# A change to a kernel

A Trainium2 kernel in raw Bass. Each change is traced through the code before it is run; then its result is given, and at the end why.

## The inputs

From the reference program:

~~~python
kernel_name = 'mk_xattn_ffn_d4_seqx_r8_3784f4'
~~~

The reference program's inputs, by name, type and shape:

~~~text
x: float32 [8, 256, 128]
ctx_1024: float32 [8, 512, 128]
fside_BxS2_0: float32 [8, 512]
mask_Bx1xSxS2_ik0: int32 [8, 1, 256, 512]
mask_BxS2_bf1: bool [8, 512]
L0_ffn_router_w: float32 [16, 128]
L0_ffn_router_b: float32 [16]
L0_ffn_w1: float32 [512, 128]
L0_ffn_b1: float32 [512]
L0_ffn_w2: float32 [128, 512]
L0_ffn_b2: float32 [128]
L1_xattn_Wv: float32 [128, 128]
L1_xattn_Wk: float32 [128, 128]
L1_xattn_Wq: float32 [128, 128]
L1_xattn_Wo: float32 [128, 128]
L1_xattn_bo: float32 [128]
L1_ffn_norm1_w: float32 [128]
L1_ffn_w1: float32 [512, 128]
L1_ffn_act_scale: float32 [1]
L1_ffn_act_bias: float32 [1]
L1_ffn_norm2_w: float32 [512]
L1_ffn_w2: float32 [128, 512]
L2_xattn_Wq: float32 [1024, 128]
L2_xattn_Wkv: float32 [2048, 128]
L2_xattn_Wout: float32 [128, 1024]
L2_xattn_b_out: float32 [128]
L2_ffn_wqkv: float32 [2, 128, 1536]
L2_ffn_q_scale: float32 [2, 64]
L2_ffn_k_scale: float32 [2, 64]
L2_ffn_wo: float32 [2, 512, 128]
L2_ffn_ln_g: float32 [2, 128]
L2_ffn_ln_b: float32 [2, 128]
L2_ffn_w1: float32 [2, 128, 682]
L2_ffn_b1: float32 [2, 682]
L2_ffn_w2: float32 [2, 341, 128]
L2_ffn_b2: float32 [2, 128]
L3_xattn_wq: float32 [128, 128]
L3_xattn_bq: float32 [128]
L3_xattn_wk: float32 [128, 128]
L3_xattn_bk: float32 [128]
L3_xattn_wv: float32 [128, 128]
L3_xattn_bv: float32 [128]
L3_xattn_wo: float32 [128, 128]
L3_xattn_bo: float32 [128]
L3_ffn_clip_x: float32 [1]
L3_ffn_clip_down: float32 [1]
L3_ffn_w_gate: float32 [352, 128]
L3_ffn_w_up: float32 [352, 128]
L3_ffn_w_down: float32 [128, 352]
~~~

## The kernel

This version passes the check below. Parts that the changes do not touch are left out, as marked.

~~~python
import numpy as np
import concourse.bass as bass
from concourse import mybir
from contextlib import ExitStack
F32 = mybir.dt.float32
BF16 = mybir.dt.bfloat16
I32 = mybir.dt.int32
U8 = mybir.dt.uint8
ACT = mybir.ActivationFunctionType
ALU = mybir.AluOpType
AX = mybir.AxisListType
P = 128
B = 8
D = 128
S = 256
KV = 512
TPB = S // P
CPB = KV // P
NT = B * TPB
PAIRS = B // 2
AHEAD = 2
HEADS = 16
LN_EPS = 1e-5
MAGIC = 12582912.0
class Signal:
    def __init__(self, nc, ctx, name):
        self.sem = ctx.enter_context(nc.semaphore(name))
        self.before = 0
    def after(self, n):
        return self.sem, n + self.before
class Ring:
# ... lines 32 to 54 left out
    def close(self, tail=0):
        total, size = self.lead + self.per * B + tail, len(self.banks)
        for n in range(size):
            for s in (self.filled[n], self.drained[n]):
                s.before += (total + size - 1 - n) // size
class Machine:
    def __init__(self, nc, ctx, dram):
        self.nc, self.dram = nc, dram
        self.signals = []
        def sig(name):
            self.signals.append(Signal(nc, ctx, name))
            return self.signals[-1]
# ... lines 67 to 74 left out
        self.normed = sig("normed")
# ... lines 76 to 116 left out
        self.zeroed = sig("zeroed")
        self.h_moved = sig("h_moved")
        self.s_filled = [sig("s_filled_even"), sig("s_filled_odd")]
        self.s_drained = [sig("s_drained_even"), sig("s_drained_odd")]
        self.st_filled = sig("st_filled")
# ... lines 122 to 128 stand in the diff
        self.first_keys_ones = sig("first_keys_ones")
        self.first_keys_filled = sig("first_keys_filled")
        self.first_keys_copied = sig("first_keys_copied")
        self.first_keys_step = sig("first_keys_step")
        self.first_keys_split = sig("first_keys_split")
# ... lines 134 to 145 stand in the diff
        self.bias_split = sig("bias_split")
        self.max_split = sig("max_split")
# ... lines 148 to 150 left out
        self.stack_landed = [sig(f"stack{n}_landed") for n in range(3)]
# ... lines 152 to 163 left out
CONSTS = [("minus_half", 64), ("ident", P), ("spread4", 4 * P), ("spread2", 8 * P),
          ("ones", P), ("band", 3 * P), ("shift", P), ("last", P),
# ... lines 166 to 168 left out
def load_constants(m, ctx):
# ... lines 170 to 197 left out
    for s in m.signals:
        s.before += {m.loaded: 32, m.tables_loaded: 0}.get(s, 2)
# ... lines 200 to 205 left out
class Norm:
# ... lines 207 to 229 left out
    def scale(self, dve, b, u, src):
        m = self.m
        for w, js in enumerate(self.halves):
            dve.wait_ge(*m.row_rstd.after(2 * b + w + 1))
            for j in js:
                dve.tensor_scalar(self.xn[u][:, j, :], src(j), self.mv[:, j, 0:1], self.rs[:, j:j + 1],
                                  ALU.subtract, ALU.mult).then_inc(m.normed.sem, 1)
# ... lines 237 to 242 left out
    def close(self, steps):
        m, t = self.m, self.tiles
        for s, n in ((m.row_stats, t), (m.row_moments, t), (m.var_eps, 2), (m.row_rstd, 2), (m.normed, t)):
            s.before += n * steps
def l0_cross_attention(m):
    nc, d, x, k = m.nc, m.dram, m.x, m.consts
    with ExitStack() as ctx:
        sb = lambda name, shape, dt=F32: sbuf(m, ctx, f"{name}_l0x", shape, dt)
# ... lines 251 to 260 left out
        first = lambda f: (0, 0, f - ring.lead)
# ... lines 262 to 264 left out
        with nc.Block() as block:
# ... lines 266 to 276 left out
            def _(pool):
                pool.memset(xnT[:, B * S:], 0.0).then_inc(m.zeroed.sem, 1)
# ... lines 279 to 305 left out
            def _(act):
# ... lines 307 to 311 left out
                act.wait_ge(*m.zeroed.after(1))
# ... lines 313 to 356 left out
        for s, n in ((m.streamed[0], 32 * (PAIRS + 1)), (m.streamed[1], 32 * PAIRS), (m.zeroed, 1), (m.h_moved, B + 2),
                     (m.scores_ready, NT + TPB), (m.max_ready, NT + TPB), (m.probs_ready, NT + TPB), (m.turned, NT),
                     (m.turned_copied, NT), (m.sums_inverted, B), (m.pv_done, B), (m.pv_copied, B)):
            s.before += n
def turn_all(m, pe, act, ring, first, src, dst, at0=0):
    for f in range(NT // 4):
        at = first(at0 + f)
        if pe is not None:
            pe.wait_ge(*m.normed.after(4 * f + 4))
# ... lines 366 to 372 left out
def l0_block_ffn(m):
# ... lines 374 to 380 left out
    with ExitStack() as ctx:
        sb = lambda name, shape, dt=F32: sbuf(m, ctx, f"{name}_l0f", shape, dt)
# ... lines 383 to 398 left out
        first = lambda f: (0, 0, f - ring.lead)
# ... lines 400 to 402 left out
        with nc.Block() as block:
# ... lines 404 to 415 left out
            def _(pool):
                pool.memset(chosenT[:], 0.0).then_inc(m.zeroed.sem, 1)
# ... lines 418 to 420 left out
            def _(dve):
# ... lines 422 to 426 left out
                dve.tensor_tensor(logits[:, :, 0:NB], ring.bank(*at[1:])[:, 0:NT * NB].rearrange("p (t n) -> p t n", n=NB),
                                  router_b[:].unsqueeze(1).to_broadcast([P, NT, NB]), ALU.add)\
# ... lines 429 to 457 left out
            def _(act):
# ... lines 459 to 466 left out
                act.wait_ge(*m.zeroed.after(1))
# ... lines 468 to 526 left out
        for s, n in ((m.loaded, 16 * (5 + HC)), (m.step, 2 * NT + 2), (m.zeroed, 1), (m.mask_ready, 1), (m.pv_done, STEPS), (m.pv_copied, STEPS),
                     (m.turned, STEPS), (m.x_updated, STEPS)):
            s.before += n
def head_attention(m, tag, hd, wq, wk, wv, wo, bo, bq=None, bk=None, bv=None, mask=None, key_mask=None, key_bias=None):
    nc, d, x, k = m.nc, m.dram, m.x, m.consts
    small = hd == D // HEADS
    G = 4 if small else 2
    NG = HEADS // G
    W = P // G
    NK = 1 if small else NG
    VW = HEADS * W
    VF = 1 if small else CPB * VW // 512
    UNITS = HEADS * TPB
# ... lines 540 to 542 left out
    masked = key_bias is None
# ... lines 544 to 548 left out
    K = Q + (0 if small else HEADS * S // 512)
# ... lines 550 to 552 left out
    after = {LAST: 2, SUMS: 3, OUT: 13} if small else {LAST: 1, SUMS: 2, OUT: 9}
# ... lines 554 to 561 left out
    assert max(after[f] for f in range(Q, V)) < UNITS - DEEP and max(after[f] for f in range(GROUP)) < UNITS - 1
    with ExitStack() as ctx:
        norm = Norm(m, ctx, NT, tag, buffers=1)
        sb = lambda name, shape, dt=F32: sbuf(m, ctx, f"{name}_{tag}", shape, dt)
# ... lines 566 to 571 left out
        q = [sb(f"q{u}", [P, HEADS, S], BF16 if small else F32) for u in range(2)]
        v = [sb(f"v{u}", [P, CPB, VW]) for u in range(2)]
        nmax = sb("nmax", [P, 2, UNITS])
        sums = sb("sums", [P, 2, TPB, HEADS])
        inv = sb("inv", [P, TPB * HEADS])
        inv_rest, nothing = sb("inv_rest", [P, TPB * HEADS]), sb("nothing", [P, TPB * HEADS])
        inv_parts = sb("inv_parts", [P, TPB, 3, HEADS], BF16)
# ... lines 579 to 584 left out
        if small:
            PAIR = HEADS // 2
            kT = [sb(f"kT{u}", [P, PAIR, KV], BF16) for u in range(2)]
# ... lines 588 to 593 left out
            first_zeros += [kT[0][:], zero[:], q[0][:]]
            later_zeros += [kT[1][:], q[1][:]]
            zeros += [q_all[:, B * S:]]
            STACK = [(0, 0, 0), (8, 0, 1), (16, 1, 0), (24, 1, 1), (48, 0, 2), (56, 2, 0)]
            NSTACK = 4 * len(STACK)
        else:
            wqk = sb("wqk", [P, HEADS, D])
# ... lines 601 to 626 left out
        if not small:
            folds = s_ps + t_ps
            QUART = HEADS // 4
# ... lines 630 to 637 left out
        first = lambda f: (0, 0, f - ring.lead)
# ... lines 639 to 644 left out
        with nc.Block() as block:
            @block.sync
            def _(sp):
# ... lines 648 to 657 left out
                def stream_bias(b, u):
                    sp.dma_start(bias_b[u][:], key_bias[0, bass.ds(b * KV, KV)].partition_broadcast(P)).then_inc(m.bias_moved[u].sem, 16)
                for u in range(2):
                    stream(u, u)
                    if key_bias is not None:
                        stream_bias(u, u)
                loads = [(wv_s[:], wv), (bo_s[:], bo)]
                if not small:
                    loads.append((wo_s[:], wo.rearrange("(g p) n -> p g n", p=P)))
                if key_mask is not None:
                    loads.append((key_u8[:, 0:B * KV], key_mask[0].partition_broadcast(P)))
                for dst, src in loads:
                    sp.dma_start(dst, src).then_inc(m.loaded.sem, 16)
                n = len(loads)
                if small:
                    sp.wait_ge(*m.zeroed.after(NPADDED))
# ... lines 674 to 683 left out
                def stack(i, u):
                    b = 2 * i + u + 1
                    sp.wait_ge(*m.parts_split.after(2 * b + 1))
                    for w in range(2):
                        for row, _, of_k in STACK:
                            sp.dma_start(kT[1 - u][64 * w + row:64 * w + row + hd, :, :], parts[64 * w:64 * w + 64, of_k, 0:KV])\
                                .then_inc(m.stacked[1 - u].sem, 16)
                    if isinstance(i, int):
                        sp.wait_ge(*m.zeroed.after(NFIRST))
                    sp.wait_ge(*m.parts_split.after(2 * b + 2))
                    for w in range(2):
                        for row, of_q, _ in STACK:
                            sp.dma_start(q[1 - u][64 * w + row:64 * w + row + hd, w:HEADS:2, :],
                                         parts[64 * w:64 * w + 64, of_q, KV:KV + S]).then_inc(m.stacked[1 - u].sem, 16)
                if small:
                    sp.wait_ge(*m.zeroed.after(NK0))
                    stack(-1, 1)
                    sp.wait_ge(*m.zeroed.after(NFIRST + NLATER))
                with sp.Fori(0, PAIRS) as i:
                    for u in range(2):
# ... lines 704 to 710 left out
                        if key_bias is not None:
                            sp.wait_ge(*m.max_ready.after(UNITS * (2 * i + u + 1)))
                            stream_bias(2 * i + u + AHEAD, u)
                for u in range(2):
                    sp.wait_ge(*m.streamed[u].after(per_load * (PAIRS + 1)))
                    if key_bias is not None:
# ... lines 717 to 720 left out
            def _(pool):
                for t in padded + first_zeros[:1]:
                    pool.memset(t, 0.0).then_inc(m.zeroed.sem, 1)
# ... lines 724 to 738 left out
                def split_inv(b):
                    part = lambda r: inv_parts[:, :, r, :]
                    heads = lambda t: t[:].rearrange("p (t h) -> p t h", h=HEADS)
# ... lines 742 to 749 left out
                if small:
                    pool.memset(first_zeros[1], 0.0).then_inc(m.zeroed.sem, 1)
                    pool.wait_ge(*m.zeroed.after(NK0))
                    pool.wait_ge(*ring.empty(*prepared(K)))
                    split(-1, 1, 0)
                    pool.memset(first_zeros[2], 0.0).then_inc(m.zeroed.sem, 1)
                    pool.wait_ge(*m.zeroed.after(NFIRST))
# ... lines 757 to 759 left out
                for t in later_zeros:
                    pool.memset(t, 0.0).then_inc(m.zeroed.sem, 1)
                pool.wait_ge(*m.zeroed.after(NFIRST + NLATER))
# ... lines 763 to 774 left out
            def _(dve):
# ... lines 776 to 824 left out
                def convert_mask(i, u):
# ... lines 826 to 829 left out
                    else:
                        of = key_u8[:, bass.ds(b * KV, KV)].unsqueeze(1)
# ... lines 832 to 875 left out
            def _(act):
                def drain(i, u, f, at, unused=False):
# ... lines 878 to 885 left out
                    if f == SUMS:
                        act.wait_ge(*ring.full(*at))
                        act.activation(invT[0:3 * HEADS, :], ring.bank(*at[1:])[0:3 * HEADS, 0:S], ACT.Copy).then_inc(ring.drains(*at[1:]), 1)
# ... lines 889 to 953 left out
            def _(pe):
                def fold_bias():
                    pe.wait_ge(*m.loaded.after(16 * NLOAD))
                    pe.matmul(t_ps[0][0:1, 0:D], k["ones"][0:1, 0:1], bo_s[:], start=True, stop=False)
# ... lines 958 to 975 left out
                def fill(i, u, f, at, unused=False):
# ... lines 977 to 982 left out
                    if f == SUMS:
                        pe.wait_ge(*m.inv_split.after(b + 1))
                        pe.wait_ge(*ring.free(*at))
                        for j in range(TPB):
                            ins = pe.matmul(bank[0:3 * HEADS, j * P:(j + 1) * P], inv_parts[:, j].rearrange("p r h -> p (r h)"), k["ident_bf"],
# ... lines 988 to 996 left out
                    elif f == OUT:
                        pe.wait_ge(*ring.free(*at))
                        pe.wait_ge(*ring.empty(at[0], at[1], at[2] + (order.index(OUT - 1) - order.index(OUT) if i is not PAIRS else -1)))
                        for j in range(TPB):
                            out = bank[:, j * D:(j + 1) * D]
                            pe.matmul(out, k["ones"][0:1, :], bo_s[:], start=True, stop=False)
# ... lines 1003 to 1024 left out
                def scores(i, u, n):
# ... lines 1026 to 1029 left out
                    pe.matmul(out, q[u][:, h, j * P:(j + 1) * P], kT[u][:, h // 2, :] if small else ctxT[u][:], start=True, stop=True)\
# ... lines 1031 to 1040 left out
                for f in range(TURNS):
                    at = first(T0 + f)
                    pe.wait_ge(*m.normed.after(4 * f + 4))
# ... lines 1044 to 1066 left out
                pe.wait_ge(*m.zeroed.after(NFIRST + NLATER))
# ... lines 1068 to 1100 left out
        for s, n in ((m.loaded, 16 * NLOAD), (m.step, NSTEP), (m.ready_made, 1), (m.qk_loaded, 16 * NQK),
                     (m.zeroed, NFIRST + NLATER), (m.streamed[0], per_load * (PAIRS + 1)),
# ... lines 1103 to 1110 left out
            s.before += n
# ... lines 1112 to 1119 left out
class FirstKeys:
    STACK = [(0, 0, 0), (8, 0, 1), (16, 1, 0), (24, 1, 1), (32, 0, 2), (40, 2, 0)]
    def __init__(self, m, tag):
        self.held = ExitStack()
        sb = lambda name, shape, dt=F32: sbuf(m, self.held, f"{name}_{tag}_first", shape, dt)
        self.m = m
        self.wk, self.bk, self.ctxT = sb("wk", [P, P]), sb("bk", [P, 1]), sb("ctxT", [P, 2 * KV])
        self.k_all, self.rest, self.zero = sb("k_all", [P, 2, KV]), sb("rest", [P, KV + S]), sb("zero", [P, KV])
        self.parts = sb("parts", [P, 3, KV + S], BF16)
# ... lines 1129 to 1140 stand in the diff
        sp.dma_start(self.ctxT[:], m.dram["ctxT"][:, 0:2 * KV]).then_inc(m.first_keys_loaded.sem, 16)
        if self.b is not None:
            sp.dma_start(self.bk[:], self.b.rearrange("o (p n) -> (o p) n", n=1)).then_inc(m.first_keys_loaded.sem, 16)
        if self.key_bias is not None:
            sp.dma_start(self.kb[:], self.key_bias).then_inc(m.first_bias_loaded.sem, 16)
# ... lines 1146 to 1152 stand in the diff
                    sp.dma_start(self.kT[b][64 * w + row:64 * w + row + HD, :, :], self.parts[64 * w:64 * w + 64, of_k, 0:KV])\
                        .then_inc(m.first_keys_landed.sem, 16)
            if self.key_bias is not None:
                if b == 0:
                    sp.wait_ge(*m.first_bias_moved.after(16))
                for w in range(2):
                    sp.dma_start(self.kT[b][64 * w + 48:64 * w + 51, :, :],
                                 self.kb_rows[3 * b:3 * b + 3, :].unsqueeze(1).to_broadcast([3, HEADS // 2, KV]))\
                        .then_inc(m.first_keys_landed.sem, 16)
    def tensor(self, pe, banks):
        m = self.m
        pe.wait_ge(*m.first_keys_loaded.after(self.loads))
        for b in range(2):
            pe.matmul(banks[b], self.wk[:], self.ctxT[:, b * KV:(b + 1) * KV], start=True, stop=True).then_inc(m.first_keys_filled.sem, 1)
    def scalar(self, act, banks):
        m = self.m
        if self.b is not None:
            act.wait_ge(*m.first_keys_loaded.after(self.loads))
# ... lines 1171 to 1174 left out
            else:
                act.activation(self.k_all[:, b, :], banks[b], ACT.Identity, bias=self.bk[:, 0:1]).then_inc(m.first_keys_copied.sem, 1)
# ... lines 1177 to 1184 stand in the diff
            pool.wait_ge(*m.first_bias_loaded.after(16))
            split_parts(pool, m.first_keys_step, 0, self.kb[:], lambda r: self.kb_parts[:, r, :], self.kb_rest[:], self.zero[0:B, :],
                        m.first_bias_split)
            at = 3
        for b in range(2):
            pool.wait_ge(*m.first_keys_copied.after(b + 1))
            if b:
                pool.wait_ge(*self.landed[0])
            split_parts(pool, m.first_keys_step, at + 3 * b, self.k_all[:, b, :], lambda r: self.parts[:, r, 0:KV], self.rest[:, 0:KV],
# ... lines 1194 to 1200 stand in the diff
def pair_attention(m, tag, wq, wk, wv, wo, bo, bq=None, bk=None, bv=None, mask=None, mask_t=None, key_bias=None):
    nc, d, x, k = m.nc, m.dram, m.x, m.consts
    HD, PP = D // HEADS, HEADS // 2
    T = B * PP
    LEAD = 7
    NST, NV = 3, 2
    biased, masked = key_bias is not None, mask is not None
    MASKED = -1e20
    first = m.first_keys
    STACK = first.STACK
    R1 = 48 + (3 if biased else 0)
    R2 = R1 + 3
    STACKED = 16 * (4 * len(STACK) + (2 if biased else 0))
# ... lines 1214 to 1229 left out
    with ExitStack() as ctx:
        sb = lambda name, shape, dt=F32: sbuf(m, ctx, f"{name}_{tag}", shape, dt)
# ... lines 1232 to 1239 left out
        kT = first.kT + [sb("kT2", [P, PP, KV], BF16)]
        q = [sb(f"q{u}", [P, PP, S], BF16) for u in range(NST)]
        bo_all = sb("bo_all", [P, D])
        v = [sb(f"v{u}", [P, CPB, HEADS * 32]) for u in range(NV)]
# ... lines 1244 to 1250 left out
        inv = sb("inv", [P, TPB, HEADS])
# ... lines 1252 to 1259 left out
        if biased:
# ... lines 1261 to 1269 left out
        CTX_PARTS = [range(2, 3), range(3, 5), range(5, B)]
        ctx_landed = lambda b: [m.ctx_landed[n].after(16) for n, part in enumerate(CTX_PARTS) if b in part][0]
# ... lines 1272 to 1278 stand in the diff
        def split_q(eng, step, at):
            split(eng, step, at, q_all[:], lambda r: parts[:, r, KV:], rest[:, KV:], zero[:, 0:S], m.q_split)
        with nc.Block() as block:
            @block.sync
            def _(sp):
# ... lines 1284 to 1291 left out
                    sp.dma_start(maskT_i[b % 2][:], mask_t[b * KV:(b + 1) * KV, :].rearrange("(c p) t -> p c t", p=P))\
                        .then_inc(m.mask_t_landed[b % 2].sem, 16)
# ... lines 1294 to 1302 stand in the diff
                            .then_inc(m.stack_landed[b % NST].sem, 16)
                    if biased:
                        sp.dma_start(kT[b % NST][64 * w + 48:64 * w + 51, :, :],
                                     kb_rows[3 * b:3 * b + 3, :].unsqueeze(1).to_broadcast([3, PP, KV]))\
                            .then_inc(m.stack_landed[b % NST].sem, 16)
# ... lines 1308 to 1318 stand in the diff
                    for w in range(2):
                        sp.dma_start(q[b % NST][64 * w + R1:64 * w + R2, 4 * half:4 * half + 4, :], mT[n % 2][12 * w:12 * w + 12, :])\
# ... lines 1321 to 1326 left out
                for dst, src in ((wo_s, wo), (bo_s, bo)):
                    sp.dma_start(dst[:], src).then_inc(m.loaded.sem, 16)
# ... lines 1329 to 1336 stand in the diff
                load_ctx(0)
# ... lines 1338 to 1348 stand in the diff
                    if masked:
                        sp.wait_ge(*m.mask_ready.after(b - 1))
# ... lines 1351 to 1367 left out
            def _(pool):
# ... lines 1369 to 1373 left out
                def convert_mask(b):
                    pool.wait_ge(*landed(m.mask_landed, b, 16))
                    if b >= 2:
                        for n in range(2):
                            pool.wait_ge(*m.s_drained[n].after(2 * PP * (b - 1)))
                    pool.tensor_scalar(mask_b[b % 2][:], mask_i[b % 2][:], 0.0, MASKED, ALU.is_equal, ALU.mult).then_inc(m.mask_ready.sem, 1)
                def convert_mask_t(b):
                    pool.wait_ge(*landed(m.mask_t_landed, b, 16))
                    if b >= 2:
                        pool.wait_ge(*m.st_filled.after(2 * PP * (b - 1)))
                    pool.tensor_scalar(maskT_b[b % 2][:], maskT_i[b % 2][:], 0.0, MASKED, ALU.is_equal, ALU.mult)\
                        .then_inc(m.mask_t_ready.sem, 1)
                def split_keys(b):
                    pool.wait_ge(*is_drained(K, b, 0))
                    pool.wait_ge(*stack_landed(b - 1))
                    if b == 2:
                        pool.wait_ge(*first.landed[1])
                    split_k(pool, m.pool_step, 6 * (b - 2) + 3)
                def split_queries(b):
                    pool.wait_ge(*is_drained(Q, b, 0))
                    if b == 1:
                        pool.wait_ge(*stack_landed(0))
                    split_q(pool, m.pool_step, 6 * (b - 1))
                def add_bias(b):
                    pool.wait_ge(*m.normed.after(TPB * (b + 1)))
                    if b == 0:
                        pool.wait_ge(*m.bo_spread.after(1))
                    rows = x[:, TPB * b:TPB * (b + 1), :]
                    pool.tensor_tensor(rows, rows, bo_all[:].unsqueeze(1).to_broadcast([P, TPB, D]), ALU.add).then_inc(m.bias_added.sem, 1)
# ... lines 1403 to 1411 left out
                power(0, 1, 1)
                power(1, 2, 2)
# ... lines 1414 to 1421 stand in the diff
                for u in range(NV):
                    pool.memset(v[u][:].rearrange("p c (h w) -> p (c h) w", w=32)[:, :, HD:HD + 1], 1.0).then_inc(m.zeroed.sem, 1)
                power(2, B, 3)
# ... lines 1425 to 1433 stand in the diff
                        order.append((8 * b - 18, split_keys, (b,)))
                        order.append((8 * b - 15.1, split_queries, (b,)))
# ... lines 1436 to 1442 left out
            def _(dve):
# ... lines 1444 to 1451 left out
                def scale(b):
# ... lines 1453 to 1455 left out
                    for j in range(TPB):
                        dve.tensor_scalar(xn[b % 2][:, j, :], x[:, TPB * b + j, :], mv[:, b, j, 0:1], rs[:, b, j:j + 1],
                                          ALU.subtract, ALU.mult).then_inc(m.normed.sem, 1)
                def maximum(t, j, w):
                    b, p = divmod(t, PP)
# ... lines 1461 to 1472 left out
                def normalise(b, j):
# ... lines 1474 to 1477 left out
                    dve.tensor_tensor(on[:, j, :].rearrange("p (h e) -> p h e", e=HD), heads[:, :, 0:HD],
                                      inv[:, j, :].unsqueeze(2).to_broadcast([P, HEADS, HD]), ALU.mult).then_inc(m.misc_drained.sem, 1)
                def add_output(b):
                    dve.wait_ge(*is_filled(OUT, b, 0))
                    dve.wait_ge(*m.bias_added.after(b + 1))
# ... lines 1483 to 1490 stand in the diff
                if bq is not None:
                    dve.tensor_scalar(bq_s[:], bq_s[:], SC, None, ALU.mult).then_inc(m.ready_made.sem, 1)
# ... lines 1493 to 1495 left out
                if bv is not None:
                    dve.wait_ge(*m.loaded.after(NLOAD))
                    dve.tensor_scalar(bv_all[:], k["ones"], bv_s[:, 0:1], None, ALU.mult).then_inc(m.ready_made.sem, 1)
# ... lines 1499 to 1513 left out
            def _(act):
# ... lines 1515 to 1526 left out
                def drain(job, b, half):
# ... lines 1528 to 1546 left out
                    if job == V:
                        if b >= NV:
                            act.wait_ge(*m.pv_done.after(4 * (b - NV + 1)))
                        else:
                            act.wait_ge(*m.zeroed.after(2 * NV))
                        act.activation(v[b % NV][:].rearrange("p c (h w) -> p (c h) w", w=32)[:, :, 0:HD],
                                       misc[:].rearrange("p (n e) -> p n e", e=HD), ACT.Copy).then_inc(drained, 1)
                    if job == MX:
                        n = 2 * b + half
                        if n >= 2:
                            act.wait_ge(*landed(m.max_moved, n - 2, 32))
                        act.activation(mT[n % 2][:], misc[0:24, 0:S], ACT.Copy).then_inc(drained, 1)
                    if job == ONT:
                        act.activation(onT[:], misc[:, 0:S], ACT.Copy).then_inc(drained, 1)
# ... lines 1561 to 1568 stand in the diff
                act.activation(bo_all[:], misc[:, 0:D], ACT.Copy).then_inc(m.bo_spread.sem, 1)
                for t in range(-LEAD, LAST_SLOT + 1):
                    for j in range(2):
                        before = t - 1 + j
                        if 0 <= before < T:
                            exponential(before, 1 - j)
# ... lines 1575 to 1580 left out
            def _(pe):
                def fill(job, b, half):
# ... lines 1583 to 1585 left out
                    if (job, b) == (XT, 1):
                        pe.wait_ge(*m.bo_spread.after(1))
                    if job == XT:
                        pe.wait_ge(*m.normed.after(TPB * (b + 1)))
# ... lines 1590 to 1619 left out
                def transposed_scores(t, j):
                    b, p = divmod(t, PP)
# ... lines 1622 to 1629 left out
                    if j == 0 and p % 4 == 0:
                        pe.wait_ge(*landed(m.max_moved, 2 * b + p // 4, 32))
                    for e in range(2):
                        c = 2 * j + e
                        for w in range(2):
                            rows = slice(64 * w, 64 * w + R2)
                            ins = pe.matmul(st_ps[j][:, w, e * S:(e + 1) * S], kT[b % NST][rows, p, c * P:(c + 1) * P], q[b % NST][rows, p, :],
                                            start=not masked, stop=not masked or e == 1)
                    ins.then_inc(m.st_filled.sem, 1)
                def scores(t, j):
                    b, p = divmod(t, PP)
                    if p == 0 and j == 0:
                        pe.wait_ge(*stack_landed(b))
                        if b < 2:
                            pe.wait_ge(*first.landed[b])
                    for w in range(2):
                        if 2 * t + j >= 1:
                            pe.wait_ge(*m.s_drained[w].after(2 * t + j))
                        rows = slice(64 * w, 64 * w + R1)
                        pe.matmul(s_ps[w][:], q[b % NST][rows, p, j * P:(j + 1) * P], kT[b % NST][rows, p, :], start=True, stop=True)\
                            .then_inc(m.s_filled[w].sem, 1)
                def outputs(group, c):
# ... lines 1652 to 1658 left out
                    for hh in range(4):
                        ins = pe.matmul(pv_ps[32 * hh:32 * hh + 32, 0:S], v[b % NV][:, c, (4 * g + hh) * 32:(4 * g + hh + 1) * 32],
# ... lines 1661 to 1667 left out
                if bv is None:
                    pe.matmul(misc[:, 0:D], k["ones"][0:1, :], bo_s[:], start=True, stop=True).then_inc(m.bo_turned.sem, 1)
                else:
                    pe.wait_ge(*m.ready_made.after(2))
                    pe.matmul(misc[:, 0:D], k["ones"][0:1, :], bo_s[:], start=True, stop=False)
                    pe.matmul(misc[:, 0:D], bv_all[:], wo_s[:], start=False, stop=True).then_inc(m.bo_turned.sem, 1)
                for t in range(-LEAD, LAST_SLOT + 1):
                    for j in range(2):
# ... lines 1676 to 1679 left out
                        if t >= 2 and (t - 2) // 2 < T // 2:
                            outputs((t - 2) // 2, 2 * (t % 2) + j)
# ... lines 1682 to 1689 stand in the diff
                     (m.s_filled[0], 2 * T), (m.s_filled[1], 2 * T), (m.s_drained[0], 2 * T), (m.s_drained[1], 2 * T),
                     (m.st_filled, 2 * T), (m.exp_done, 2 * T), (m.pv_done, T // 2), (m.pv_copied, T // 2),
                     (m.misc_filled, len(jobs)), (m.misc_drained, len(jobs)),
                     (m.sums_inverted, NT), (m.ready_made, 2 if bq is not None else 0)):
            s.before += n
# ... lines 1695 to 1701 stand in the diff
    first.held.close()
def l1_cross_attention(m):
# ... lines 1704 to 1710 left out
def l3_cross_attention(m):
    d = m.dram
    pair_attention(m, "l3x", d["L3_xattn_wq"], d["L3_xattn_wk"], d["L3_xattn_wv"], d["L3_xattn_wo"], d["L3_xattn_bo"],
                   bq=d["L3_xattn_bq"], bk=d["L3_xattn_bk"], bv=d["L3_xattn_bv"], key_bias=d["time_bias"])
def l1_bit_ffn(m):
# ... lines 1716 to 1721 left out
    with ExitStack() as ctx:
        sb = lambda name, shape, dt=F32: sbuf(m, ctx, f"{name}_l1f", shape, dt)
# ... lines 1724 to 1750 left out
        with nc.Block() as block:
# ... lines 1752 to 1772 left out
            def _(dve):
# ... lines 1774 to 1789 left out
                def quantise(s, n, at, tiles, rows, src, weight, r, dst, summed, width):
                    dve.tensor_tensor(r[:, rows, :], src[:, rows, :], weight[:].unsqueeze(1).to_broadcast([P, tiles, width]), ALU.mult)\
# ... lines 1792 to 1816 left out
                dve.wait_ge(*m.normed.after(NT))
# ... lines 1818 to 1835 left out
            def _(act):
                for j in range(NT):
                    act.wait_ge(*m.normed.after(j + 1))
# ... lines 1839 to 1870 left out
            def _(pe):
                pe.wait_ge(*m.ready_made.after(1))
                pe.matmul(w_ps[:], k["ones"], wsum[:], start=True, stop=True).then_inc(m.max_spread.sem, 1)
# ... lines 1874 to 1908 left out
        for s, n in ((m.loaded, 96), (m.ready_made, 2), (m.max_spread, 1), (m.step, SETUP + 6 + NT + ROW_STEPS * STEPS),
# ... lines 1910 to 1913 left out
            s.before += n
# ... lines 1915 to 1930 left out
def local_attention(m, layer):
    nc, d, x, k = m.nc, m.dram, m.x, m.consts
    NH, HD = 8, 64
    INNER = NH * HD
    NG = NH // 2
# ... lines 1936 to 1947 left out
    after = {QK: 1, QK + 1: 1, QK + 2: 2, QK + 3: 2, LAST: 1, SUMS: 2, TURN: 1, TURN + 1: 3, TURN + 2: 3, TURN + 3: 4, SPREAD: 5,
             SPREAD + 1: 5, V: 4, V + 1: 6, OUT: 6}
# ... lines 1950 to 1956 left out
    with ExitStack() as ctx:
        sb = lambda name, shape, dt=F32: sbuf(m, ctx, f"{name}_l2a{layer}", shape, dt)
# ... lines 1959 to 1971 left out
        kT = [sb(f"kT{u}", [P, NG, S]) for u in range(2)]
# ... lines 1973 to 1976 left out
        inv_parts = sb("inv_parts", [P, TPB, 3, HEADS], BF16)
# ... lines 1978 to 1986 left out
        first = lambda f: (0, 0, f - ring.lead)
# ... lines 1988 to 1993 left out
        def other_half(eng, j, w):
            for hf in range(2):
                to, of = slice(32 * hf, 32 * hf + 32), slice(32 - 32 * hf, 64 - 32 * hf)
                eng.tensor_tensor(other[:, j, w, :, to], qk[:, j, w, :, of], tb[:, w, j, to].unsqueeze(1).to_broadcast([P, NH, 32]),
                                  ALU.mult).then_inc(m.rotated.sem, 1)
        with nc.Block() as block:
# ... lines 2000 to 2008 left out
            def _(pool):
                zeros = [hT[:, B * S:], o[1][:], nothing[:], inv_parts[:], invT[:]] + [t[:] for t in q]
                for t in zeros:
                    pool.memset(t, 0.0).then_inc(m.zeroed.sem, 1)
                pool.memset(sums[:, 1], 1.0).then_inc(m.zeroed.sem, 1)
                pool.wait_ge(*m.ready_made.after(6))
                pool.sem_inc(m.passed.sem, 1)
                pool.wait_ge(*m.zeroed.after(8))
# ... lines 2017 to 2053 left out
            def _(dve):
                shift_tokens(m, None, dve, None, ring, first, hb)
                dve.wait_ge(*m.loaded.after(64))
                for w, (a, bb) in enumerate((("rot_qa", "rot_qb"), ("rot_ka", "rot_kb"))):
                    sc = lambda lo, n: scales[:, w, lo:lo + n].unsqueeze(1).to_broadcast([P, TPB, n])
# ... lines 2059 to 2066 left out
                dve.wait_ge(*m.zeroed.after(8))
# ... lines 2068 to 2074 left out
                def own_part(b, j, at):
# ... lines 2076 to 2080 left out
                    dve.tensor_tensor(own[:, j], qk[:, j], ta[:, :, j, :].unsqueeze(2).to_broadcast([P, 2, NH, HD]), ALU.mult)\
                        .then_inc(m.step.sem, 1)
                def normalise(b, j):
# ... lines 2084 to 2094 left out
                    dve.tensor_tensor(heads, heads, rn[:, j * 2 * NH:(j + 1) * 2 * NH].unsqueeze(2).to_broadcast([P, 2 * NH, HD]),
                                      ALU.mult).then_inc(m.normed.sem, 1)
# ... lines 2097 to 2162 left out
            def _(act):
# ... lines 2164 to 2168 left out
                def drain(i, u, f, at, unused=False):
# ... lines 2170 to 2184 left out
                    if TURN <= f < V and (f - TURN) % 2:
                        j = (f - TURN) // 2
                        act.wait_ge(*ring.full(*at))
                        act.activation(kT[1 - u][:, :, j * P:(j + 1) * P], ring.bank(*at[1:])[:].rearrange("p (g t) -> p g t", t=P), ACT.Copy)\
# ... lines 2189 to 2192 left out
                    if f == SUMS:
                        act.wait_ge(*ring.full(*at))
                        act.activation(invT[0:3 * HEADS, :], ring.bank(*at[1:])[0:3 * HEADS, 0:S], ACT.Copy).then_inc(ring.drains(*at[1:]), 1)
# ... lines 2196 to 2203 left out
                act.wait_ge(*m.zeroed.after(8))
# ... lines 2205 to 2242 left out
            def _(pe):
# ... lines 2244 to 2256 left out
                pe.wait_ge(*m.zeroed.after(8))
                def fill(i, u, f, at, prepares=None, unused=False):
# ... lines 2259 to 2271 left out
                    elif f < V:
                        j, w = divmod(f - TURN, 2)
                        pe.wait_ge(*m.normed.after(TPB * (b + 1) + j + 1))
# ... lines 2275 to 2283 left out
                    elif f == SUMS:
                        pe.wait_ge(*m.inv_split.after(b + 1))
                        pe.wait_ge(*ring.free(*at))
                        for j in range(TPB):
                            ins = pe.matmul(bank[0:3 * HEADS, j * P:(j + 1) * P], inv_parts[:, j].rearrange("p r h -> p (r h)"), k["ident_bf"],
# ... lines 2289 to 2317 left out
                def scores(i, u, n):
                    out = s_ps[n % DEEP]
                    pe.matmul(out[:, 0:P], q[u][:, n, 0:P], kT[u][:, n // 2, 0:P], start=True, stop=True)
                    pe.matmul(out[:, P:BAND], q[u][:, n, P:S], kT[u][:, n // 2, :], start=True, stop=True)\
# ... lines 2322 to 2355 left out
        for s, n in ((m.loaded, 64), (m.ready_made, 8), (m.step, CHAIN * B), (m.inv_step, 3 * (B + 1)),
                     (m.inv_split, B + 1), (m.unshifted, 1), (m.zeroed, 8), (m.h_moved, B + 1),
                     (m.h_squared, TPB * B), (m.rotated, 4 * TPB * B), (m.squares_ready, TPB * B), (m.powers_ready, TPB * B),
                     (m.normed, TPB * B), (m.scores_ready, NH * B), (m.max_ready, TPB * NH * B),
                     (m.probs_ready, TPB * NH * B), (m.turned, NH * B), (m.turned_copied, NH * B), (m.sums_inverted, B + 1)):
            s.before += n
def gelu_ffn(m, layer):
# ... lines 2363 to 2371 left out
    with ExitStack() as ctx:
        sb = lambda name, shape, dt=F32: sbuf(m, ctx, f"{name}_l2f{layer}", shape, dt)
# ... lines 2374 to 2390 left out
        first = lambda f: (0, 0, f - ring.lead)
        assert PAIRS == NB
        with nc.Block() as block:
            @block.sync
            def _(sp):
                loads = [(w1[:], d["L2_ffn_w1"][layer]), (b2[:], d["L2_ffn_b2"][layer].rearrange("(p o) -> p o", o=1)),
                         (lg[:], d["L2_ffn_ln_g"][layer].rearrange("(p o) -> p o", o=1)),
                         (lb[:], d["L2_ffn_ln_b"][layer].rearrange("(p o) -> p o", o=1))]
                for c, r in enumerate(ROWS):
                    loads.append((w2[0:r, c, :], d["L2_ffn_w2"][layer, c * P:c * P + r, :]))
                    for w in range(2):
                        lo = w * HID + c * P
                        loads.append((b1[0:r, w, c:c + 1], d["L2_ffn_b1"][layer, lo:lo + r].rearrange("(p o) -> p o", o=1)))
                assert len(loads) == NLOAD
                for dst, src in loads:
# ... lines 2406 to 2459 left out
            def _(pe):
                shift_tokens(m, pe, None, None, ring, first, hb)
                for f in range(TURNS):
                    at = first(SHIFTS + f)
                    pe.wait_ge(*m.normed.after(4 * f + 4))
# ... lines 2465 to 2499 left out
        for s, n in ((m.loaded, 16 * NLOAD), (m.unshifted, 1), (m.pv_done, NB), (m.pv_copied, NB), (m.turned, NB), (m.x_updated, NB)):
            s.before += n
def l2_local_transformer(m):
    nc, x = m.nc, m.x
    m.first_keys = FirstKeys(m, "l3x")
    with ExitStack() as ctx:
        norm = Norm(m, ctx, NT, "l2t", buffers=1, dummies=TPB)
        y, m.y_padded = norm.xn[0], norm.padded[0]
        with nc.Block() as block:
# ... lines 2509 to 2512 left out
            def _(dve):
                norm.vector(dve, 0, 0, lambda j: x[:, j, :])
                dve.memset(m.y_padded[:, 0:TPB, :], 0.0).then_inc(m.zeroed.sem, 1)
                dve.wait_ge(*m.normed.after(NT))
                dve.wait_ge(*m.zeroed.after(1))
        m.zeroed.before += 1
# ... lines 2519 to 2529 left out
        m.step.before += 1
def l3_quantised_ffn(m):
    nc, d, x, k = m.nc, m.dram, m.x, m.consts
    I = 352
# ... lines 2534 to 2539 left out
    with ExitStack() as ctx:
        sb = lambda name, shape, dt=F32: sbuf(m, ctx, f"{name}_l3f", shape, dt)
# ... lines 2542 to 2548 left out
        clips, sig = sb("clips", [P, 2]), sb("sig", [P, 2])
# ... lines 2550 to 2560 left out
        with nc.Block() as block:
            @block.sync
            def _(sp):
                loads = [(wd[:], d["L3_ffn_w_down"]), (clips[:, 0:1], d["L3_ffn_clip_x"][0, :].partition_broadcast(P)),
# ... lines 2565 to 2571 left out
                sp.wait_ge(*m.loaded.after(16 * len(loads)))
# ... lines 2573 to 2576 left out
            def _(dve):
# ... lines 2578 to 2619 left out
                dve.wait_ge(*m.normed.after(NT))
# ... lines 2621 to 2644 left out
                with dve.Fori(0, NB // 2) as i:
                    for u in range(2):
                        n = 2 * i + u
                        dve.wait_ge(*m.pv_done.after(n + 1))
                        dve.tensor_tensor(part[u][:], y_ps[u][:].rearrange("p (t d) -> p t d", d=D),
                                          dB[:].unsqueeze(1).to_broadcast([P, TB, D]), ALU.mult).then_inc(m.pv_copied.sem, 1)
# ... lines 2651 to 2831 left out
~~~

## The check

Each version is built for the chip and then run in the instruction-level simulator with its race detector on. The run must end, and the outputs must be finite and agree with the reference within bounds. A version can fail by a data race, a semaphore race, a deadlock, NaN or inf, wrong values, a read of memory that it has not written, or a refusal by the build. The simulator fills memory that was never written with NaN and refuses most reads of bytes that still belong to an earlier tile.

## Change 1, to the kernel above

~~~diff
--- before.py
+++ after.py
@@ -122,7 +122,6 @@
         self.exp_done = sig("exp_done")
         self.misc_filled = sig("misc_filled")
         self.misc_drained = sig("misc_drained")
-        self.kT_ready = sig("kT_ready")
         self.first_keys_loaded = sig("first_keys_loaded")
         self.first_bias_loaded = sig("first_bias_loaded")
         self.first_keys_zeroed = sig("first_keys_zeroed")
@@ -134,12 +133,10 @@
         self.first_bias_split = sig("first_bias_split")
         self.first_bias_moved = sig("first_bias_moved")
         self.first_keys_landed = sig("first_keys_landed")
-        self.q_ready = sig("q_ready")
         self.bo_turned = sig("bo_turned")
         self.bo_spread = sig("bo_spread")
         self.bias_added = sig("bias_added")
         self.bias_loaded = sig("bias_loaded")
-        self.ones_ready = sig("ones_ready")
         self.ones_moved = sig("ones_moved")
         self.k_split = sig("k_split")
         self.q_split = sig("q_split")
@@ -1129,12 +1126,14 @@
         self.kT = [sb(f"kT{b}", [P, HEADS // 2, KV], BF16) for b in range(2)]
         self.kb, self.kb_rest, self.kb_parts = sb("kb", [B, KV]), sb("kb_rest", [B, KV]), sb("kb_parts", [B, 3, KV], BF16)
         self.kb_rows = sb("kb_rows", [3 * B, KV], BF16)
+        self.ones = sb("ones", [3, KV], BF16)
     def takes(self, wk, bk=None, key_bias=None):
         self.w, self.b, self.key_bias = wk, bk, key_bias
         self.loads = 32 + (16 if bk is not None else 0)
-        self.moves = 16 * (2 * len(self.STACK) + (2 if key_bias is not None else 0))
+        self.moves = 16 * (2 * len(self.STACK) + (4 if key_bias is not None else 2))
+        self.ones_row = 51 if key_bias is not None else 48
         self.all_split = self.m.first_keys_split.after(2)
-        self.landed = [self.m.first_keys_landed.after(self.moves * (b + 1)) for b in range(2)]
+        self.landed = [self.m.first_keys_landed.after(self.moves * (b + 1) + 32 * (1 - b)) for b in range(2)]
     def sync(self, sp):
         m, HD = self.m, D // HEADS
         sp.dma_start(self.wk[:], self.w).then_inc(m.first_keys_loaded.sem, 16)
@@ -1146,7 +1145,12 @@
             sp.wait_ge(*m.first_bias_split.after(1))
             sp.dma_start(self.kb_rows[:], self.kb_parts[:]).then_inc(m.first_bias_moved.sem, 16)
         for b in range(2):
-            sp.wait_ge(*m.first_keys_ones.after(b + 1))
+            if b == 0:
+                sp.wait_ge(*m.first_keys_ones.after(1))
+                for kT in self.kT:
+                    for r in (self.ones_row, 64 + self.ones_row):
+                        sp.dma_start(kT[r:r + 3, :, :], self.ones[:].unsqueeze(1).to_broadcast([3, HEADS // 2, KV]))\
+                            .then_inc(m.first_keys_landed.sem, 16)
             sp.wait_ge(*m.first_keys_split.after(b + 1))
             for w in range(2):
                 for row, _, of_k in self.STACK:
@@ -1177,8 +1181,7 @@
     def gpsimd(self, pool):
         m = self.m
         pool.memset(self.zero[:], 0.0).then_inc(m.first_keys_zeroed.sem, 1)
-        for b in range(2):
-            pool.memset(self.kT[b][:], 1.0).then_inc(m.first_keys_ones.sem, 1)
+        pool.memset(self.ones[:], 1.0).then_inc(m.first_keys_ones.sem, 1)
         pool.wait_ge(*m.first_keys_zeroed.after(1))
         at = 0
         if self.key_bias is not None:
@@ -1194,7 +1197,7 @@
                         self.zero[:], m.first_keys_split)
     def close(self):
         m, biased = self.m, self.key_bias is not None
-        for s, n in ((m.first_keys_loaded, self.loads), (m.first_bias_loaded, 16 * biased), (m.first_keys_zeroed, 1), (m.first_keys_ones, 2),
+        for s, n in ((m.first_keys_loaded, self.loads), (m.first_bias_loaded, 16 * biased), (m.first_keys_zeroed, 1), (m.first_keys_ones, 1),
                      (m.first_keys_filled, 2), (m.first_keys_copied, 2), (m.first_keys_step, 6 + 3 * biased), (m.first_keys_split, 2),
                      (m.first_bias_split, int(biased)), (m.first_bias_moved, 16 * biased), (m.first_keys_landed, 2 * self.moves)):
             s.before += n
@@ -1272,7 +1275,8 @@
         ctx_of = lambda b: ctxT[:, (b - 2) * KV:(b - 1) * KV] if b >= 2 else first.ctxT[:, b * KV:(b + 1) * KV]
         landed = lambda sems, b, per: sems[b % len(sems)].after(per * (b // len(sems) + 1))
         QUERIES = 16 * 2 * len(STACK)
-        stack_landed = lambda b: m.stack_landed[b % NST].after(STACKED * (b // NST + (b % NST == 2)) + (QUERIES if b % NST < 2 else 0))
+        ONES = [2 * biased, 2 * biased, 2 + 2 * biased]
+        stack_landed = lambda b: m.stack_landed[b % NST].after(STACKED * (b // NST + (b % NST == 2)) + (QUERIES if b % NST < 2 else 0) + 16 * ONES[b % NST])
         split = split_parts
         def split_k(eng, step, at):
             split(eng, step, at, k_all, lambda r: parts[:, r, 0:KV], rest[:, 0:KV], zero[:], m.k_split)
@@ -1294,9 +1298,7 @@
                 def stack_k(b, w):
                     if w == 0:
                         sp.wait_ge(*m.k_split.after(b - 1))
-                        if b < NST:
-                            sp.wait_ge(*m.kT_ready.after(1))
-                        else:
+                        if b >= NST:
                             sp.wait_ge(*m.st_filled.after(2 * PP * (b - NST + 1)))
                     for row, _, of_k in STACK:
                         sp.dma_start(kT[b % NST][64 * w + row:64 * w + row + HD, :, :], parts[64 * w:64 * w + 64, of_k, 0:KV])\
@@ -1308,11 +1310,17 @@
                 def stack_q(b, w):
                     if w == 0:
                         sp.wait_ge(*m.q_split.after(b + 1))
-                        if biased and 0 < b < NST:
-                            sp.wait_ge(*m.q_ready.after(b))
                     for row, of_q, _ in STACK:
                         sp.dma_start(q[b % NST][64 * w + row:64 * w + row + HD, :, :], parts[64 * w:64 * w + 64, of_q, KV:])\
                             .then_inc(m.stack_landed[b % NST].sem, 16)
+                def set_ones(n):
+                    for w in range(2):
+                        if n == 2:
+                            sp.dma_start(kT[n][64 * w + R1:64 * w + R2, :, :], first.ones[:].unsqueeze(1).to_broadcast([3, PP, KV]))\
+                                .then_inc(m.stack_landed[n].sem, 16)
+                        if biased:
+                            sp.dma_start(q[n][64 * w + 48:64 * w + 51, :, :], first.ones[:, 0:S].unsqueeze(1).to_broadcast([3, PP, S]))\
+                                .then_inc(m.stack_landed[n].sem, 16)
                 def move_max(b, half):
                     n = 2 * b + half
                     sp.wait_ge(*is_drained(MX, b, half))
@@ -1329,8 +1337,7 @@
                 if bv is not None:
                     sp.dma_start(bv_s[:], bv.rearrange("o (p n) -> (o p) n", n=1)).then_inc(m.loaded.sem, 16)
                 sp.dma_start(wv_s[:], wv).then_inc(m.loaded.sem, 16)
-                if biased:
-                    sp.wait_ge(*m.ones_ready.after(1))
+                set_ones(0)
                 sp.wait_ge(*m.q_split.after(1))
                 stack_q(0, 1)
                 sp.wait_ge(*stack_landed(0))
@@ -1338,11 +1345,13 @@
                 if masked:
                     load_mask_t(0)
                     load_mask(1)
+                set_ones(1)
                 stack_q(1, 0)
                 stack_q(1, 1)
                 load_ctx(1)
                 if masked:
                     load_mask_t(1)
+                set_ones(2)
                 move_max(0, 0)
                 load_ctx(2)
                 for b in range(2, B):
@@ -1414,8 +1423,6 @@
                 if masked:
                     convert_mask(0)
                 pool.wait_ge(*m.normed.after(2 * TPB))
-                if biased:
-                    pool.memset(q[1][:], 1.0).then_inc(m.q_ready.sem, 1)
                 for u in range(NV):
                     pool.memset(v[u][:], 0.0).then_inc(m.zeroed.sem, 1)
                 pool.wait_ge(*m.zeroed.after(NV))
@@ -1425,9 +1432,6 @@
                 split_queries(1)
                 if masked:
                     convert_mask_t(0)
-                pool.memset(kT[2][:], 1.0).then_inc(m.kT_ready.sem, 1)
-                if biased:
-                    pool.memset(q[2][:], 1.0).then_inc(m.q_ready.sem, 1)
                 order = []
                 for b in range(B):
                     if b >= 2:
@@ -1483,8 +1487,6 @@
                     rows = x[:, TPB * b:TPB * (b + 1), :]
                     dve.tensor_tensor(rows, misc[:, 0:S].rearrange("p (t e) -> p t e", e=D), rows, ALU.add).then_inc(m.misc_drained.sem, 1)
                 moments(0, 1)
-                if biased:
-                    dve.memset(q[0][:], 1.0).then_inc(m.ones_ready.sem, 1)
                 scale(0)
                 moments(1, 2)
                 dve.wait_ge(*m.qk_loaded.after(NQK))
@@ -1561,8 +1563,6 @@
                 drain(XT, 0, 0)
                 drain(Q, 0, 0)
                 act.wait_ge(*m.q_split.after(1))
-                if biased:
-                    act.wait_ge(*m.ones_ready.after(1))
                 for row, of_q, _ in STACK:
                     act.dma_start(q[0][row:row + HD, :, :], parts[0:64, of_q, KV:]).then_inc(m.stack_landed[0].sem, 16)
                 act.wait_ge(*m.bo_turned.after(1))
@@ -1682,8 +1682,7 @@
                         if 2 * t + j in filled_at:
                             fill(*filled_at[2 * t + j])
         for s, n in ((m.loaded, NLOAD), (m.qk_loaded, NQK), (m.row_stats, NT), (m.row_moments, NT), (m.var_eps, 3), (m.row_rstd, 3),
-                     (m.normed, NT), (m.ones_ready, int(biased)), (m.kT_ready, 1), (m.q_ready, (NST - 1) * biased),
-                     (m.zeroed, 2 * NV), (m.bo_turned, 1), (m.bo_spread, 1), (m.bias_added, B),
+                     (m.normed, NT),                      (m.zeroed, 2 * NV), (m.bo_turned, 1), (m.bo_spread, 1), (m.bias_added, B),
                      (m.step, 3), (m.pool_step, 6 * (B - 1) - 3), (m.k_split, B - 2), (m.q_split, B),
                      (m.inv_step, 6 * B), (m.max_split, 2 * B), (m.max_moved[0], 32 * B), (m.max_moved[1], 32 * B),
                      (m.mask_ready, B if masked else 0), (m.mask_t_ready, B if masked else 0),
@@ -1695,7 +1694,7 @@
         for s in m.ctx_landed[:len(CTX_PARTS)]:
             s.before += 16
         for n, s in enumerate(m.stack_landed):
-            s.before += STACKED * len(range(n, B, NST)) - (STACKED - QUERIES if n < 2 else 0)
+            s.before += STACKED * len(range(n, B, NST)) - (STACKED - QUERIES if n < 2 else 0) + 16 * ONES[n]
         if masked:
             for s in m.mask_landed + m.mask_t_landed:
                 s.before += 16 * (B // 2)
~~~

### Trace

1. The diff, hunk by hunk.
- Machine: signals `kT_ready`, `q_ready`, `ones_ready` go.
- FirstKeys init: new tile `ones` [3, 512] bf16.
- `takes`: `moves`, `ones_row` and the `landed` values change.
- FirstKeys.sync: four DMAs of `ones` into both kT tiles, with the ones wait only at b == 0.
- FirstKeys.gpsimd: two kT memsets become one memset of `ones`. close: `first_keys_ones` 2 becomes 1.
- pair_attention: `ONES`, a new term in `stack_landed`.
- stack_k and stack_q lose waits; `set_ones(n)` is added and called for 0, 1, 2.
- pool: memsets of q[1], kT[2], q[2] go. DVE: memset of q[0] goes. ACT: one wait goes.
- Closing counts: three signals leave, `16 * ONES[n]` is added.

2. Which rows does PE read, now that no whole tile is filled? `scores` reads rows 64w to 64w+R1 of q and kT; `transposed_scores` reads to 64w+R2. Biased: R1 = 51, R2 = 54. Unbiased: 48 and 51. STACK rows are 0, 8, 16, 24, 32, 40 with HD = 8, so stacked DMAs fill 0..47 on both halves.
 - kT biased: 48..50 from `kb_rows`, 51..53 from ones (`ones_row` 51).
 - kT unbiased: 48..50 from ones (`ones_row` 48).
 - kT[2] gets ones at `64 * w + R1:64 * w + R2`, the same rows.
 - q biased: 48..50 from `first.ones[:, 0:S]`, 51..53 from `move_max`, whose `4 * half` slices cover eight pairs in two trips.
 - q unbiased: 48..50 from `move_max`.
 Every row in a printed matmul slice has a writer. Rows 54..63 and 118..127 are now unwritten, but no printed operand reaches them.

3. Do constant rows survive later batches? Batch 3 reuses kT[0] and q[0]. Its stacked DMAs write 0..47, bias writes kT 48..50, and max writes q from R1. The kT rows at R1..R2 and the biased q rows 48..50 are never overwritten, so the first fill is still there at b = 3, 6, at b = 4, 7 and at b = 5.

4. `first_keys_landed`, biased. `moves` = 16 * (12 + 4) = 256. Trip b = 0 issues 4 ones DMAs, 12 stack and 2 bias: 18 * 16 = 288. `landed[0]` = 256 + 32 = 288. Trip b = 1 adds 14 * 16 = 224, giving 512 = 2 * 256. Unbiased: `moves` = 224; b = 0 gives (4 + 12) * 16 = 256 = 224 + 32; b = 1 adds 192, giving 448. `close` adds 2 * `moves`, equal in both cases.

5. Could an increment from trip b = 1 help meet `landed[0]`, as the Trainium skill's DMA page warns for transfers in flight on one semaphore? The pool runs `pool.wait_ge(*self.landed[0])` before split b = 1, and sync waits `first_keys_split.after(2)` before b = 1's DMAs. No later increment can exist at that wait. All four ones DMAs, those for kT[1] included, are inside the 288.

6. `ones` itself. The pool memset increments `first_keys_ones` to 1; sync waits `after(1)` before the first read. The closing count is 1. In pair_attention, sync reads `first.ones` again, from the same engine that already waited, and nothing printed writes it again. It stays allocated until `first.held.close()` after the pair block. PE's `stack_landed(b)` waits for b = 0, 1, 2 cover the reads finishing before that.

7. `stack_landed`. QUERIES = 192. STACKED = 16 * 26 = 416 biased, 384 unbiased. Biased ONES = [2, 2, 4]; unbiased [0, 0, 2].
 - b = 0 biased: 192 + 32 = 224. Issued: 2 ones, 6 from ACT and 6 from sync `stack_q(0, 1)`: 14 * 16 = 224.
 - b = 1: the same 224, with `set_ones(1)` and both `stack_q` calls.
 - b = 2: 416 + 64 = 480. `set_ones(2)` makes 4 DMAs, then 12 k, 2 bias and 12 q: 30 * 16 = 480. Unbiased: 2 + 24 = 26, 416 = 384 + 32.
 - b = 3: 416 + 192 + 32 = 640 = 224 + 416.
 - b = 7: 2 * 416 + 192 + 32 = 1056, all of slot 1.
 Closing: slot 0 has b = 0, 3, 6, so 3 * 416 - 224 + 32 = 1056, against 224 + 832 = 1056. Slot 2 has 2 * 416 + 64 = 896, against 480 + 416 = 896. Equal.

8. May batch 3's increments satisfy the wait for batch 0? `stack_k(3)` needs `st_filled` of batch 0, which PE makes only after `stack_landed(0)`. The `st_filled` wait is kept under `if b >= NST`. Slot 2's early ones DMAs share the semaphore with batch 2, but every printed wait on it is for the full total.

9. Removed waits. `kT_ready`, `q_ready` and `ones_ready` ordered a memset before DMAs into the same tile. With the memsets gone, those writes are disjoint rows: 0..47 against 48..50 and R1..R2. Did `kT_ready` guard anything else for `stack_k(2)`? `k_split.after(1)` stays and comes from `split_keys(2)`, later on pool than the old memset. For `stack_q`, `q_split.after(b + 1)` stays. For ACT, `q_split.after(1)` guards the read of `parts`.

10. Does PE see the ones before the read? `scores` at p = 0, j = 0 waits `stack_landed(b)` and, below 2, `first.landed[b]`. `transposed_scores` waits for `max_moved`, whose chain passes through scores of that batch. The start lines of that function are left out, but this chain is enough.

11. Deadlock: `set_ones` holds no waits, so the three calls on sync cannot block. The DVE and pool lose only memsets, each without a wait of its own.

12. Legality. The source [3, 512] broadcast to [3, 8, 512] has the shape of the existing `kb_rows` copy. Dtypes are bf16 on both sides, so no cast on a hardware queue. Partition steps are in dim 0 only; a repeated source is allowed, destinations name each element once. The memset starts at partition 0.

13. Space: `ones` costs 1024 bytes per partition for the whole life of FirstKeys, through the L2 layers for l3x. The total cannot be formed from the printed lines.

14. Weighing. No fault found. The riskiest new access is PE's read of rows R1..R2 of kT[2] and 48..50 of q, no longer memset; `pe.wait_ge(*stack_landed(b))` with exact totals closes it. What remains is the unseen space total and any left-out use of the removed names. The forecast is a pass.

Verdict before the run: it passes the check (chance of passing: 88 in 100).

### Result

The version passed the check. It also gave the right result on a Trainium2 chip.

## Why change 1 passed

A near version failed with a semaphore race:

~~~text
SemaphoreRace: Pool (I-765) waits for semaphore $184 first_keys_landed >= 226, which can be met by SP (I-714) (incremented it to 18), SP (I-715) (incremented it to 34), SP (I-717) (incremented it to 50), SP (I-718) (incremented it to 66), SP (I-719) (incremented it to 82), SP (I-720) (incremented it to 98), SP (I-721) (incremented it to 114), SP (I-722) (incremented it to 130), SP (I-723) (incremented it to 146), SP (I-724) (incremented it to 162), SP (I-725) (incremented it to 178), SP (I-726) (incremented it to 194), SP (I-727) (incremented it to 210), SP (I-728) (incremented it to 226) and also by SP (I-717) (incremented it to 50), SP (I-718) (incremented it to 66), SP (I-719) (incremente [cut]
~~~

From that version to this one:

~~~diff
--- before.py
+++ after.py
@@ -1134,5 +1134,5 @@
         self.ones_row = 51 if key_bias is not None else 48
         self.all_split = self.m.first_keys_split.after(2)
-        self.landed = [self.m.first_keys_landed.after(self.moves * (b + 1)) for b in range(2)]
+        self.landed = [self.m.first_keys_landed.after(self.moves * (b + 1) + 32 * (1 - b)) for b in range(2)]
     def sync(self, sp):
         m, HD = self.m, D // HEADS
@@ -1148,8 +1148,8 @@
             if b == 0:
                 sp.wait_ge(*m.first_keys_ones.after(1))
-            for w in range(2):
-                r = 64 * w + self.ones_row
-                sp.dma_start(self.kT[b][r:r + 3, :, :], self.ones[:].unsqueeze(1).to_broadcast([3, HEADS // 2, KV]))\
-                    .then_inc(m.first_keys_landed.sem, 16)
+                for kT in self.kT:
+                    for r in (self.ones_row, 64 + self.ones_row):
+                        sp.dma_start(kT[r:r + 3, :, :], self.ones[:].unsqueeze(1).to_broadcast([3, HEADS // 2, KV]))\
+                            .then_inc(m.first_keys_landed.sem, 16)
             sp.wait_ge(*m.first_keys_split.after(b + 1))
             for w in range(2):
~~~

The easiest place to break was Pool's `pool.wait_ge(*self.landed[0])`, which guards `parts` before the second split overwrites it.

In the near version each trip issued its own two ones DMAs. The second trip's pair had no wait of its own before it, because `sp.wait_ge(*m.first_keys_split.after(b + 1))` comes after. Those increments could therefore fall among the first trip's. The message fits the unbiased case: `>= 226` is a base of 2 plus 14 * 16 = 224, namely I-714, I-715 and the twelve from I-717 to I-728. The alternative set is cut off, so that it includes the second trip's ones DMAs is likely, not printed.

Here all four ones DMAs are issued at b == 0, and `32 * (1 - b)` counts the extra two: 16 * 16 = 256 unbiased, 18 * 16 = 288 biased. The next increments are the second trip's stack DMAs. They need `first_keys_split.after(2)`, which Pool signals only after it has passed `landed[0]`. Only one set of increments can meet the wait.

The deciding rule is in the message: different increments must not be able to meet one wait. The skill's DMA page gives the chip side: with two DMAs in flight on one semaphore, the later one's early engine completions can fill the earlier one's count.

The trace in hindsight. Step 5 decided it: it asked whether the second trip could help meet `landed[0]` and closed it with the split wait and the four ones DMAs counted in. Recounting step 4 gives 288 and 512 biased, 256 and 448 unbiased; step 7 gives 224, 480, 640, 1056 and 896. Step 10's chain from scores to `max_moved` rests partly on left-out lines, and step 13 had no space total. The pass settles the build and space doubt, and the chip run gave the right result.

To carry over. When a change adds DMAs to a semaphore shared by successive trips of a loop, check that no DMA of the next trip can be issued before either the waiter has passed the current total or all the increments it counts have been made, and that the total counts every DMA issued ahead.
